# A change to a kernel

A Trainium2 kernel in raw Bass for eight cores. Each change is traced through the code before it is run; then its result is given, and at the end why.

## The inputs

From the reference program:

~~~python
kernel_name = 'mk_seq_postln_d1_jaxref_r4_c762b7'
~~~

The reference program's inputs, by name, type and shape, before any split over the cores:

~~~text
L0_attn_x: float32 [2, 2048, 256]
L0_attn_ln1_g: float32 [256]
L0_attn_ln1_b: float32 [256]
L0_attn_Wq: float32 [256, 1024]
L0_attn_Wk: float32 [256, 1024]
L0_attn_Wv: float32 [256, 1024]
L0_attn_Wo: float32 [1024, 256]
L0_attn_ln2_g: float32 [256]
L0_attn_ln2_b: float32 [256]
L0_attn_Wf1: float32 [256, 1024]
L0_attn_Wf2: float32 [1024, 256]
L0_ffn_q_w: float32 [256, 256]
L0_ffn_q_b: float32 [256]
L0_ffn_k_w: float32 [256, 128]
L0_ffn_k_b: float32 [128]
L0_ffn_v_w: float32 [256, 128]
L0_ffn_v_b: float32 [128]
L0_ffn_o_w: float32 [256, 256]
L0_ffn_o_b: float32 [256]
L0_ffn_router_w: float32 [256, 8]
L0_ffn_router_b: float32 [8]
L0_ffn_w1: float32 [8, 256, 512]
L0_ffn_b1: float32 [8, 512]
L0_ffn_w2: float32 [8, 512, 256]
L0_ffn_b2: float32 [8, 256]
~~~

## The kernel

This version passes the check below. Parts that the changes do not touch are left out, as marked.

~~~python
from contextlib import ExitStack
import concourse.bass as bass
from concourse import mybir
F32 = mybir.dt.float32
BF16 = mybir.dt.bfloat16
U32 = mybir.dt.uint32
F32R = mybir.dt.float32r
ACT = mybir.ActivationFunctionType
ALU = mybir.AluOpType
AX = mybir.AxisListType
P = 128
B, T, D = 2, 2048, 256
ST = 512
NT = ST // P
STEPS = T // ST
CORES = B * STEPS
DC = D // P
H = 16
DH = 64
# ... lines 20 to 22 left out
LAT = D // 2
KPH = LAT // H
VW = KPH + 1
PARTS = 3
E = 8
# ... lines 28 to 36 left out
class Steps:
    def __init__(self, sem):
        self.sem, self.n = sem, 0
    def mark(self, instruction):
        self.n += 1
        instruction.then_inc(self.sem, 1)
class Handover:
    def __init__(self, nc, ctx):
        def sem(name):
            return ctx.enter_context(nc.semaphore(name))
        self.feat_own = ctx.enter_context(nc.sbuf_tensor("feat_own", [P, DC, ST], F32))
        with (
            nc.sbuf_tensor("ks", [P, KEY_SETS, T], BF16) as self.ks,
            nc.sbuf_tensor("qs", [P, KEY_SETS, ST], BF16) as self.qs,
# ... lines 51 to 59 left out
        self.stack_ld = [sem(f"stack_ld{h}") for h in range(H)]
# ... lines 61 to 69 left out
def linear_attention_stage(nc, a, scratch, hand, ec):
    ctx = ExitStack()
    with ctx:
# ... lines 73 to 76 left out
        def sem(name):
            return ctx.enter_context(nc.semaphore(name))
        wk, wq, feat_own, ks, qs, v_all = hand.wk, hand.wq, hand.feat_own, hand.ks, hand.qs, hand.v_all
# ... lines 80 to 82 left out
        wo = sb("wo", [P, PAIRS, D])
# ... lines 84 to 92 left out
        x_norm = sb("x_norm", [P, NT, D])
        x = sb("x", [P, NT, D])
        xn = sb("xn", [P, NT, D])
        feat_parts = sb("feat_parts", [P, 2, DC, ST], F32R)
        stats = sb("stats", [P, NT, 6])
        meanvar = sb("meanvar", [P, NT, 2])
        var_eps = sb("var_eps", [P, NT])
        rstd = sb("rstd", [P, NT])
# ... lines 101 to 104 left out
        ex = sb("ex", [P, 2, ST])
        feat = ex
        qT = sb("qT", [P, PAIRS, ST])
        kT = sb("kT", [P, PAIRS, ST])
        work = sb("work", [P, 8, ST])
# ... lines 110 to 118 left out
        feat2_parts = sb("feat2_parts", [P, 2, DC, ST], F32R)
        hidden_parts = sb("hidden_parts", [P, 2, 2, ST], F32R)
        vt = sb("vt", [P, H, DH + 1])
        den = sb("den", [P, 2, 2, 4])
        state = sb("state", [P, PAIRS, 2, DH + 1])
        x1 = sb("x1", [P, NT, D])
        y = x1
        x3 = sb("x3", [P, NT, D])
        parts = [sb("parts", [P, PARTS, ST], BF16)[:, :, :], qT[:, 0:PARTS, 0:ST // 2].bitcast(BF16)]
# ... lines 128 to 180 left out
        FFN = [bank[:, 0:D] for bank in (NUM[0], NUM[1], U, TR)]
# ... lines 182 to 190 left out
        def _(sp):
            sp.dma_start(x_norm[:, 0:NT // 2, :], xs[:, 0:NT // 2, :]).then_inc(x_first_ld[0], 16)
            for i, name in enumerate(("L0_attn_Wk", "L0_attn_Wq")):
                sp.dma_start(staged(i), by_chunk(a[name])).then_inc(in_ld[i], 16)
            sp.wait_ge(small_ld, SMALL)
            sp.dma_start(wo[:, :, :], by_chunk(a["L0_attn_Wo"])).then_inc(w_ld, 16)
            for dst, name in ((kw, "L0_ffn_k_w"), (vw, "L0_ffn_v_w")):
                sp.dma_start(dst[:, :, :], by_chunk(a[name])).then_inc(w_ld, 16)
            q_cols = by_chunk(a["L0_ffn_q_w"]).rearrange("p c (h d) -> p c h d", h=H)
            for c in range(DC):
                sp.dma_start(qw[:, c, :].rearrange("p (h d) -> p h d", h=H), q_cols[:, c, :, 0:KPH]).then_inc(w_ld, 16)
            def store_values(g):
                sp.wait_ge(v2_taken, g + 1)
                sp.dma_start(scratch["v"][:, g * NT:(g + 1) * NT, :], vst[:, :, :]).then_inc(v_stored, 16)
            def store_keys(g):
                sp.dma_start(scratch["k"][:, :, g * ST:(g + 1) * ST], parts[0]).then_inc(parts_stored, 16)
            def load_keys(steps, cols):
                sp.wait_ge(parts_stored, 16 * steps)
                for h in range(KEY_SETS):
                    sp.wait_ge(hand.k_minus, h + 1)
                    done = hand.last_keys_ld if h == 0 and cols.start else hand.stack_ld[h]
                    sp.dma_start(key_rows(ks, h, cols), stacked_keys(scratch, h, cols)).then_inc(done, 16)
            for g in range(STEPS - 1):
                if g == STEPS - 2:
                    load_keys(g, slice(0, g * ST))
                store_values(g)
                sp.wait_ge(parts_ready, g + 1)
                store_keys(g)
            load_keys(STEPS - 1, slice((STEPS - 2) * ST, (STEPS - 1) * ST))
            sp.wait_ge(hand.q_clear, 1)
            for j in range(PARTS):
                sp.wait_ge(q_made, MADE[j])
                sp.dma_start(qs[j * PARTS * KPH:(j + 1) * PARTS * KPH, 0, :], parts[1][0:KPH, j, :].rearrange(
                    "d (o s) -> d o s", o=1).broadcast_to([KPH, PARTS, ST])).then_inc(hand.stack_ld[0], 16)
            for j in range(PARTS):
                sp.dma_start(scratch["q"][:, j, :, :], parts[1][:, j, :]).then_inc(hand.queries_stored, 16)
            sp.wait_ge(k_made, MADE[-1])
# ... lines 228 to 230 left out
        def _(pool):
# ... lines 232 to 237 left out
            def root(k, g):
                pool.wait_ge(var_ready[k], g + 1)
                pool.tensor_tensor(rstd[:, :], var_eps[:, :], minus_half[:, :], ALU.pow).then_inc(rstd_ready[k], 1)
# ... lines 241 to 251 left out
            def split_late(i, w, name):
                src = by_chunk(a[name])
                n = w.shape[2] // 2
                for half in range(2):
                    rows = slice(half * n, half * n + n)
                    stage = x3[:, :, :].rearrange("p t d -> p (t d)").rearrange("p (c k) -> p c k", c=n)
                    pool.dma_start(stage, src[:, rows, :]).then_inc(late_ld, 16)
                    loaded.n += 16
                    pool.wait_ge(late_ld, loaded.n)
                    for k in range(2):
                        part = (slice(None), slice(k * 512, k * 512 + 512)) if n == 1 else (slice(2 * k, 2 * k + 2), slice(None))
                        high, low = (w[:, m, rows, :][:, part[0], part[1]] for m in range(2))
# ... lines 264 to 269 left out
            def add_input(g):
                pool.wait_ge(norm_ready[1], g * NT + NT)
                pool.tensor_tensor(x1[:, :, :], x1[:, :, :], x[:, :, :], ALU.add).then_inc(skip_ready, 1)
                pool.wait_ge(skip_ready, g + 1)
            def clear_stacks():
                pool.wait_ge(rstd_ready[2], STEPS - 1)
                pool.wait_ge(k_full, STEPS * PAIRS)
                for h in range(KEY_SETS):
                    pool.memset(ks[64:ROWS, h, :].bitcast(F32), TWO_MINUS_ONES).then_inc(hand.k_minus, 1)
                pool.wait_ge(hand.k_minus, KEY_SETS)
                pool.wait_ge(q_full, STEPS * PAIRS)
                pool.memset(qs[64:ROWS, :, :].bitcast(F32), 0.0).then_inc(hand.q_clear, 1)
# ... lines 282 to 284 left out
            def body(g, first, last):
# ... lines 286 to 288 left out
                if first:
                    for i, (w, name) in enumerate(((wv, "L0_attn_Wv"), (wf1, "L0_attn_Wf1"), (wf2, "L0_attn_Wf2"))):
                        split_late(i, w, name)
                if not first:
# ... lines 293 to 299 left out
                root1(1, slice(0, NT - 1), 2 * g + 1)
                root1(1, slice(NT - 1, NT), 2 * g + 2)
# ... lines 302 to 310 left out
            root1(2, slice(0, NT - 1), STEPS)
            root1(2, slice(NT - 1, NT), STEPS + 1)
        W_ALL = 16 * 5
        @block.vector
        def _(v):
            own = Steps(dve)
            def split_input(i, half):
                w = (wk, wq)[i]
                cols = slice(512 * half, 512 * half + 512)
# ... lines 320 to 326 left out
            def split_feat(g, c):
# ... lines 328 to 330 left out
                own.mark(v.tensor_copy(feat_parts[:, 0, c, :], feat[:, c, :]))
                v.wait_ge(dve, own.n)
                v.tensor_tensor(feat_parts[:, 1, c, :], feat[:, c, :], feat_parts[:, 0, c, :], ALU.subtract).then_inc(feat_split, 1)
            def statistics(k, g, src):
                for t in range(NT):
                    if k == 0 and g == 0 and t % 2 == 0:
                        v.wait_ge(x_first_ld[t // 2], 16)
                    own.mark(v.bn_stats(stats[:, t, :], src(t)))
                v.wait_ge(dve, own.n)
                for t in range(NT):
                    own.mark(v.bn_aggr(meanvar[:, t, :], stats[:, t, :]))
                v.wait_ge(dve, own.n)
                v.tensor_scalar(var_eps[:, :], meanvar[:, :, 1], EPS_LN, None, ALU.add).then_inc(var_ready[k], 1)
            def normalise(k, g, src, dst):
                v.wait_ge(rstd_ready[k], g + 1)
                for t in range(NT):
                    v.tensor_scalar(dst[:, t, :], src(t), meanvar[:, t, 0:1], rstd[:, t:t + 1],
                                    ALU.subtract, ALU.mult).then_inc(norm_ready[k], 1)
            def statistics1(k, tiles, source, counts):
                for t in tiles:
                    v.wait_ge(source, counts(t))
                    own.mark(v.bn_stats(stats1[:, t, :], y_tile(t)))
                v.wait_ge(dve, own.n)
                for t in tiles:
                    own.mark(v.bn_aggr(meanvar1[:, t, :], stats1[:, t, :]))
                v.wait_ge(dve, own.n)
                cols = slice(tiles[0], tiles[-1] + 1)
                v.tensor_scalar(var_eps1[:, cols], meanvar1[:, cols, 1], EPS_LN, None, ALU.add).then_inc(var_ready[k], 1)
            def residual_statistics(g, tiles):
                statistics1(1, tiles, u_taken, lambda t: g * U_USES + (3 * t + 3 if t < NT - 1 else U_USES))
            def normalise1(k, tiles, done):
                v.wait_ge(rstd_ready[k], done)
                for t in tiles:
                    v.tensor_scalar(x3[:, t, :], y_tile(t), meanvar1[:, t, 0:1], rstd1[:, t:t + 1],
                                    ALU.subtract, ALU.mult).then_inc(norm_ready[k], 1)
            def phi_keys(g, n):
                v.wait_ge(k_exp, g * PAIRS + n + 1)
                v.scalar_tensor_tensor(kT[:, n, :], Z[n % 4][:, :], 0.0, ex[:, n % 2, :], ALU.max, ALU.add).then_inc(k_phi, 1)
            def phi_queries(g, n):
                v.wait_ge(q_exp, g * PAIRS + n + 1)
                v.scalar_tensor_tensor(qT[:, n, :], query_bank(g, n)[:, :], 0.0, ex[:, n % 2, :], ALU.max, ALU.add).then_inc(q_phi, 1)
            def mask(g, ch, q):
# ... lines 373 to 375 left out
                v.tensor_tensor(att[:, 8 * (q // 2) + q % 2:8 * (q // 2) + 8:2, :], KQ[q % 2][:, :].rearrange("p (h s) -> p h s", h=4),
                                causal[:, :].rearrange("p (o s) -> p o s", o=1).broadcast_to([P, 4, P]), ALU.mult).then_inc(masked, 1)
            def update(g, ch, half, use):
                v.wait_ge(u_full, g * U_USES + use + 1)
                pairs = slice(4 * half, 4 * half + 4)
                for o in range(2):
                    rows = slice(o * DH, (o + 1) * DH)
                    add = v.tensor_tensor(state[rows, pairs, o, :], state[rows, pairs, o, :],
                                          U[rows, 0:4 * (DH + 1)].rearrange("p (i w) -> p i w", i=4), ALU.add)
                add.then_inc(u_taken, 1)
            def divide(g, ch, half):
# ... lines 387 to 392 left out
                own.mark(v.tensor_scalar(den[:, half, :, :], outs[:, :, :, DH], EPS_DEN, None, ALU.max))
                v.wait_ge(dve, own.n)
                own.mark(v.reciprocal(den[:, half, :, :], den[:, half, :, :]))
                v.wait_ge(dve, own.n)
                v.tensor_tensor(o_rows[half].rearrange("p (b h d) -> p b h d", b=2, h=4), outs[:, :, :, 0:DH],
                                den[:, half, :, :].rearrange("p b (h w) -> p b h w", w=1).broadcast_to([P, 2, 4, DH]),
                                ALU.mult).then_inc(o_ready, 1)
            def residual(g, ch, use):
# ... lines 401 to 403 left out
                v.tensor_tensor(x1[:, ch, :], U[:, 0:D], x[:, ch, :], ALU.add).then_inc(u_taken, 1)
            def next_values(g):
# ... lines 406 to 408 left out
                v.tensor_tensor(vst[:, :, :], (LAST_V if g == STEPS - 1 else V2)[:, :].rearrange("p (t n) -> p t n", t=NT),
                                vb[:, :].rearrange("p (o n) -> p o n", o=1).broadcast_to([P, NT, LAT]), ALU.add).then_inc(v2_taken, 1)
            def split_first(g):
# ... lines 412 to 414 left out
                own.mark(v.tensor_copy(parts[0][:, 0, :], proj[:, 0, :]))
                v.wait_ge(dve, own.n)
                own.mark(v.tensor_tensor(rest[:, 0, :], proj[:, 0, :], parts[0][:, 0, :], ALU.subtract))
            def split_others(g):
                v.wait_ge(dve, own.n)
                own.mark(v.tensor_copy(parts[0][:, 1, :], rest[:, 0, :]))
# ... lines 421 to 431 left out
            def keep_own(g):
                v.wait_ge(norm_taken[2], g * DC + DC)
                mine = own_step[:, g:g + 1]
                if g == 0:
                    v.tensor_scalar(feat_own[:, :, :], feat3[:, :, :], mine, None, ALU.mult).then_inc(own_added, 1)
                else:
                    v.wait_ge(own_added, g)
                    v.scalar_tensor_tensor(feat_own[:, :, :], feat3[:, :, :], mine, feat_own[:, :, :],
                                           ALU.mult, ALU.add).then_inc(own_added, 1)
            def split_feat2(g):
                for c in range(DC):
                    v.wait_ge(norm_taken[1], g * DC + c + 1)
                    own.mark(v.tensor_copy(feat2_parts[:, 0, c, :], feat2[:, c, :]))
# ... lines 445 to 447 left out
            def split_hidden(g, j):
# ... lines 449 to 452 left out
                own.mark(v.tensor_copy(high, gelu[j % 3]))
# ... lines 454 to 460 left out
            def add_feed_forward(g):
                v.wait_ge(skip_ready, g + 1)
                for t in range(NT):
                    v.wait_ge(ffn_full, g * NT + t + 1)
                    v.tensor_tensor(y[:, t, :], FFN[t], x1[:, t, :], ALU.add).then_inc(ffn_taken, 1)
# ... lines 466 to 468 left out
            def body(g, first, last):
                for n in range(PAIRS):
                    phi_queries(g, n)
                    if n == 1 and not first:
                        add_feed_forward(g - 1)
                    if n == 3 and not first:
                        statistics(2, g - 1, y_tile)
                if first:
                    v.wait_ge(made, 5)
                for ch in range(NT):
# ... lines 479 to 482 left out
                    if ch == 1 and not first:
# ... lines 484 to 486 left out
                    if ch == 2 + first and not last:
# ... lines 488 to 492 left out
                    if ch == 1 + first and not last:
                        v.wait_ge(x_norm_ld, g * 16 + 16)
                        statistics(0, g + 1, x_tile)
                    if ch == NT - 1 and not first:
# ... lines 497 to 509 left out
                    if ch == NT - 1:
                        if first:
# ... lines 512 to 515 left out
                if not first and not last:
# ... lines 517 to 531 left out
                else:
                    for n in range(K_EARLY, PAIRS):
                        phi_keys(g + 1, n)
                        if n == PAIRS - 3 and not first:
                            split_first(g - 1)
                        if n == PAIRS - 2 and not first:
# ... lines 538 to 567 left out
            v.tensor_scalar(qw[:, :, :], qw[:, :, :], own_step[:, STEPS - 1:STEPS], None, ALU.mult).then_inc(own_scaled, 1)
# ... lines 569 to 572 left out
            v.scalar_tensor_tensor(feat_own[:, :, :], feat3[:, :, :], own_step[:, STEPS - 1:STEPS], feat_own[:, :, :],
                                   ALU.mult, ALU.add).then_inc(own_added, 1)
# ... lines 575 to 581 left out
        def _(s):
# ... lines 583 to 587 left out
            s.dma_start(qb[:, :], a["L0_ffn_q_b"].rearrange("(h e d) -> h e d", h=H, e=2)[:, 0, :]
# ... lines 589 to 591 left out
            s.dma_start(vb[:, :], a["L0_ffn_v_b"].rearrange("(o n) -> o n", o=1).broadcast_to([P, LAT])).then_inc(small_ld, 16)
# ... lines 593 to 625 left out
            def body(g, first, last):
# ... lines 627 to 632 left out
                for ch in range(NT):
# ... lines 634 to 643 left out
                    for half in range(2):
                        if ch == NT - 2 and not first:
# ... lines 646 to 652 left out
                if not first:
# ... lines 654 to 679 left out
        def _(pe):
            def turn(blocks, full, into=TR):
                for i, block_in in enumerate(blocks):
# ... lines 683 to 694 left out
            def split_project(dst, lhs, rhs, full):
                products = [(c, i, j) for c in range(DC) for i, j in ((0, 0), (0, 1), (1, 0))]
                for k, (c, i, j) in enumerate(products):
# ... lines 698 to 742 left out
            def scores(g, ch, half):
# ... lines 744 to 747 left out
                for i in range(4):
                    pair = 4 * half + i
                    for o in range(2):
                        rows = slice(o * DH, (o + 1) * DH)
                        last = pe.matmul(KQ[o][:, i * P:(i + 1) * P], kT[rows, pair, ch * P:(ch + 1) * P],
                                         qT[rows, pair, ch * P:(ch + 1) * P], start=True, stop=True)
# ... lines 754 to 804 left out
            def attention_out(g, ch, use):
# ... lines 806 to 809 left out
                project(U[:, 0:D], lambda c: oT[:, c, :], lambda c: wo[:, c, :], u_full, PAIRS)
# ... lines 811 to 845 left out
            def body(g, first, last):
                for n in range(0 if first else 2, PAIRS):
                    query_projection(g, n)
                for ch in range(NT):
                    def turn_another(c):
                        if c == 0:
                            pe.wait_ge(keys_taken, g * 8 + 2 * ch + 2)
                        if ch == NT - 2 and not first:
# ... lines 854 to 881 left out
                if not first and not last:
# ... lines 883 to 886 left out
                if not first:
                    next_keys(g - 1, g * 8 + 8)
                attention_out(g, NT - 1, 3 * NT - 1)
                if not last:
                    pe.wait_ge(v_taken, g * 8 + 8)
                    if not first:
# ... lines 893 to 902 left out
                def hidden(j):
                    if j == 0:
                        pe.wait_ge(feat2_split, g * DC + DC)
                        if first:
# ... lines 907 to 918 left out
                def hidden_out(j):
# ... lines 920 to 924 left out
                    for t in range(NT):
                        for k, (h, w) in enumerate(((0, 0), (0, 1), (1, 0))):
# ... lines 927 to 957 left out
TG = 1
GROUPS = H // TG
KEY_TILES = T // P
STACK = PARTS * PARTS * KPH
ROWS = 96
UNITS = 2 * NT
RAWS = 2 * UNITS
LEAD = TG * RAWS + 8
VM = 32
PARTIALS = P // VM
QUADS = KEY_TILES // PARTIALS
KEY_SETS = 4
FIRST_AFTER, AFTER = 1, 3
FOUR = 4
LATE_HEADS = 2
# ... lines 973 to 978 stand in the diff
def place_of(unit):
    g, u = divmod(unit, UNITS)
    if g == 0:
        half, tile = divmod(u, NT)
    else:
# ... lines 984 to 987 left out
class ExpertConstants:
    def __init__(self, nc, ctx):
        def sb(name, shape, dt=F32):
            return ctx.enter_context(nc.sbuf_tensor(name, shape, dt))
        self.ow, self.rw = sb("ow", [P, D]), sb("rw", [P, DC, E])
        self.ob, self.b1 = sb("ob", [P, DC]), sb("b1", [P, E, EC])
        self.rb, self.b2 = sb("rb", [P, NT, E]), sb("b2", [E, D])
        self.ident = sb("c_ident", [P, P])
        self.iota_i, self.iota = sb("iota_i", [P, E], mybir.dt.int32), sb("iota", [P, E])
# ... lines 997 to 1000 left out
def experts_constants(pool, a, ec):
# ... lines 1002 to 1008 left out
    for t in range(NT):
        pool.dma_start(ec.rb[:, t, :], a["L0_ffn_router_b"].rearrange("(o n) -> o n", o=1).broadcast_to([P, E])).then_inc(ec.ld, 16)
    identity_matrix(pool, ec.ident[:, :], ec.made)
    pool.iota(ec.iota_i[:, :], pattern=[[1, E]], base=0, channel_multiplier=0).then_inc(ec.made, 1)
# ... lines 1013 to 1015 left out
def softmax_attention_stage(nc, a, scratch, w1, w2, ec, hand):
    ctx = ExitStack()
    with ctx:
# ... lines 1019 to 1022 left out
        def sem(name):
            return ctx.enter_context(nc.semaphore(name))
        identb = sb("identb", [P, P], BF16)
        qs, ks, v_all = hand.qs, hand.ks, hand.v_all
        w_in = sb("w_in", [P, 2, FOUR, 512])
        v_in = w_in[:, 1, :, :].rearrange("p i (c n) -> p (i c) n", n=LAT)
        pt = sb("pt", [P, 2 * PARTIALS, ST])
        tops = sb("tops", [P, 2, NT, 2])
        top, rest = sb("top", [P, 2, NT]), sb("rest", [P, NT])
# ... lines 1032 to 1039 stand in the diff
        S1 = [ps(f"raw{i}", [P, 1024]) for i in range(2)]
        S2 = [ps(f"shifted{i}", [P, 512]) for i in range(2)]
        AV = ps("av", [P, 512])
        TR = ps("turned_tops", [PARTS * TG * NT, P], BF16)
        LAST_SUM = [S1[0][:, i * 512:i * 512 + NT * VW].rearrange("p (t w) -> p t w", t=NT) for i in range(LATE_HEADS)]
        LAST_TURNED = S1[1][P - LAST:P, 0:ST]
        def score_bank(r):
            if r < TAIL:
                return S2[r % 2][:, :]
            return (S2[0][:, :], S2[1][:, :], S1[1][:, 0:512], S1[1][:, 512:1024])[r % 4]
        stack_ld = hand.stack_ld
        shift_ld = [sem(f"shift_ld{i}") for i in range(2)]
        av_stored = [sem(f"av_stored{i}") for i in range(2)]
        w_ld = [sem(f"b_w_ld{i}") for i in range(2)]
        tops_max, tops_split = sem("tops_max"), sem("tops_split")
        w_split = sem("w_split")
        b_made, av_clear = sem("b_made"), sem("av_clear")
        v_ld, v_set = sem("v_ld"), hand.v_set
        raw_full, raw_taken = sem("raw_full"), sem("raw_taken")
# ... lines 1059 to 1065 stand in the diff
        def stack_loads(h):
            return 16 * (1 + PARTS if h == 0 else 4 if h < KEY_SETS else 2)
        @block.sync
        def _(sp):
            def load_stack(h):
                if h >= KEY_SETS:
                    sp.wait_ge(shifted_full, (h - KEY_SETS + 1) * KEY_TILES)
                if h:
                    sp.dma_start(query_rows(qs, h), scratch["q"][h].rearrange("j d s -> (j d) s").rearrange("r (o s) -> r o s", o=1)
                                 .broadcast_to([PARTS * KPH, PARTS, ST])).then_inc(stack_ld[h], 16)
                cols = slice(0 if h >= KEY_SETS else (STEPS - 1) * ST, T)
                sp.dma_start(key_rows(ks, h, cols), stacked_keys(scratch, h, cols)).then_inc(stack_ld[h] if h else hand.last_keys_ld, 16)
            def load_shift(g):
                sp.wait_ge(rows_ready, g + 1)
                sp.dma_start(qs[STACK:STACK + PARTS, g % KEY_SETS, :].rearrange("r (q s) -> r q s", s=P),
                             top_rows[:, g % 2, :]).then_inc(shift_ld[g % 2], 16)
            def store_output(h):
                sp.wait_ge(av_taken, h + 1)
                for q in range(PARTIALS):
                    sp.dma_start(scratch["av"][h, :, q, :], av_out[q * VM:q * VM + VW, h % 2, :]).then_inc(av_stored[h % 2], 16)
            sp.wait_ge(hand.parts_stored, 16 * STEPS)
            for h in range(KEY_SETS):
                if h == 1:
                    sp.wait_ge(hand.queries_stored, 16 * PARTS)
                load_stack(h)
            load_shift(0)
            for h in range(H):
                if h % TG == TG - 1 and h // TG + 1 < GROUPS:
                    load_shift(h // TG + 1)
                if h < EARLY_HEADS:
# ... lines 1096 to 1107 stand in the diff
            pool.wait_ge(b_made, 1)
            pool.affine_select(out=identb[:, :], in_=identb[:, :], compare_op=ALU.not_equal, fill=1.0, base=0,
                               pattern=[[-1, P]], channel_multiplier=1).then_inc(b_made, 1)
            pool.wait_ge(hand.v_stored, 16 * STEPS)
            pool.dma_start(v_in, scratch["v"]).then_inc(v_ld, 16)
            pool.wait_ge(v_set, 1)
            pool.wait_ge(v_ld, 16)
            pool.tensor_copy(v_all[:, :, :, 0:KPH].rearrange("p c h d -> p (c h) d"),
                             v_in.rearrange("p c (h d) -> p (c h) d", d=KPH)).then_inc(v_set, 1)
            def load_weights(e):
                if e >= 2:
                    pool.wait_ge(w_split, (e - 1) * 2 * FOUR)
                pool.dma_start(w_in[:, e % 2, 0:2, :], a["L0_ffn_w1"][e].rearrange("(c p) n -> p c n", p=P)).then_inc(w_ld[e % 2], 16)
                pool.dma_start(w_in[:, e % 2, 2:4, :].rearrange("p i (j d) -> p (i j) d", d=D),
                               a["L0_ffn_w2"][e].rearrange("(j p) d -> p j d", p=P)).then_inc(w_ld[e % 2], 16)
            def split_weights(e):
                if e < E - 1:
                    load_weights(e + 1)
                pool.wait_ge(w_ld[e % 2], 32 * (e // 2 + 1))
                for u in range(FOUR):
                    w = w1[:, e, u, :, :] if u < 2 else w2[:, e, u - 2, :, :]
                    pool.tensor_copy(w[:, 0, :], w_in[:, e % 2, u, :]).then_inc(w_split, 1)
                    pool.wait_ge(w_split, (e * FOUR + u) * 2 + 1)
                    pool.tensor_tensor(w[:, 1, :], w_in[:, e % 2, u, :], w[:, 0, :], ALU.subtract).then_inc(w_split, 1)
            def split_tops(g):
                pool.wait_ge(tops_max, g + 1)
                if g:
                    pool.wait_ge(tops_turned, g)
                pool.tensor_copy(top_parts[:, 0, :], top[:, g % 2, :]).then_inc(tops_split, 1)
                pool.wait_ge(tops_split, 3 * g + 1)
                pool.tensor_tensor(rest[:, :], top[:, g % 2, :], top_parts[:, 0, :], ALU.subtract).then_inc(tops_split, 1)
                pool.wait_ge(tops_split, 3 * g + 2)
# ... lines 1140 to 1145 stand in the diff
                    pool.wait_ge(v_set, 2)
                elif g == 1:
# ... lines 1148 to 1160 stand in the diff
            own = Steps(dve)
            def maxima(u):
                g, tile, half = place_of(u)
                v.wait_ge(raw_full, u + 1)
                v.tensor_reduce(tops[:, g % 2, tile, half:half + 1], S1[u % 2][:, :], axis=AX.X, op=ALU.max)\
                 .then_inc(raw_taken, 1)
            def larger_tops(g):
                v.wait_ge(raw_taken, (g + 1) * TG * UNITS)
                if g >= 2:
                    v.wait_ge(tops_ready, g - 1)
                v.tensor_tensor(top[:, g % 2, :], tops[:, g % 2, :, 0], tops[:, g % 2, :, 1], ALU.max).then_inc(tops_max, 1)
            def take_rows(g):
                v.wait_ge(tops_turned, g + 1)
                if g >= 2:
# ... lines 1175 to 1189 stand in the diff
                own.mark(v.memset(ec.ao[P - LAST:P, :], 0.0))
                own.mark(v.memset(last_out[:, :, :], 0.0))
                own.mark(v.tensor_tensor(pick[:, :], ec.ident[:, 0:VW], ec.ident[:, VM:VM + VW], ALU.add))
                for q in range(2, PARTIALS):
                    v.wait_ge(dve, own.n)
                    done = v.tensor_tensor(pick[:, :], pick[:, :], ec.ident[:, q * VM:q * VM + VW], ALU.add)
                    if q < PARTIALS - 1:
                        own.mark(done)
                done.then_inc(pick_ready, 1)
            def last_outputs():
                for i in range(LATE_HEADS):
                    v.wait_ge(last_full, i + 1)
                    own.mark(v.reciprocal(last_den[:, i, :, :], LAST_SUM[i][:, :, KPH:VW]))
                    v.wait_ge(dve, own.n)
                    cols = slice(LAST - (LATE_HEADS - i) * KPH, LAST - (LATE_HEADS - 1 - i) * KPH)
                    v.tensor_tensor(last_out[:, :, cols], LAST_SUM[i][:, :, 0:KPH],
                                    last_den[:, i, :, :].broadcast_to([P, NT, KPH]), ALU.mult).then_inc(last_ready, 1)
                v.wait_ge(last_turned, 1)
                v.wait_ge(dve, own.n)
                v.tensor_tensor(ec.ao[P - LAST:P, :], ec.ao[P - LAST:P, :], LAST_TURNED, ALU.add)
            for g in range(GROUPS):
                first = g * TG * UNITS
                for u in range(after(g - 1) if g else 0, TG * UNITS):
                    maxima(first + u)
                larger_tops(g)
                if g < GROUPS - 1:
                    for u in range(after(g)):
                        maxima(first + TG * UNITS + u)
# ... lines 1218 to 1222 left out
        def _(s):
            def take_output(h):
                s.wait_ge(av_quad, (h + 1) * QUADS)
                if h >= 2:
                    s.wait_ge(av_stored[h % 2], h // 2 * 16 * PARTIALS)
                s.activation(av_out[:, h % 2, :], AV[:, :], ACT.Copy).then_inc(av_taken, 1)
            s.wait_ge(hand.v_stored, 16 * STEPS)
            for r in range(H * KEY_TILES):
                s.wait_ge(shifted_full, r + 1)
                if r >= 2 * PARTIALS:
                    s.wait_ge(av_quad, r // PARTIALS - 1)
                s.activation(pt[:, r % (2 * PARTIALS), :], score_bank(r), ACT.Exp, scale=KPH ** -0.5).then_inc(exp_done, 1)
                if r % KEY_TILES == PARTIALS - 1 and r >= KEY_TILES:
                    take_output(r // KEY_TILES - 1)
            take_output(H - 1)
        @block.tensor
        def _(pe):
            def raw(k):
                if k >= H * RAWS:
# ... lines 1242 to 1251 left out
                last = pe.matmul(S1[unit % 2][:, part * 512:(part + 1) * 512], qs[0:ROWS, h % KEY_SETS, tile * P:(tile + 1) * P],
                                 ks[0:ROWS, h % KEY_SETS, quarter * 512:(quarter + 1) * 512], start=True, stop=True)
                if part:
                    last.then_inc(raw_full, 1)
            def turn_tops(g):
                pe.wait_ge(tops_ready, g + 1)
# ... lines 1258 to 1262 left out
            def raw_and_turn(k):
                raw(k)
                g, at = divmod(k, TG * RAWS)
                if 0 < g <= GROUPS and at == 2 * after(g - 1) - 1:
                    turn_tops(g - 1)
            def shifted(r):
                h, c = divmod(r, KEY_TILES)
# ... lines 1270 to 1272 left out
                if r >= TAIL + 4:
                    pe.wait_ge(exp_done, r - 3)
                elif r >= TAIL + 2:
                    pe.wait_ge(raw_taken, H * UNITS)
                elif r >= 2:
                    pe.wait_ge(exp_done, r - 1)
                pe.matmul(score_bank(r), ks[0:ROWS, h % KEY_SETS, c * P:(c + 1) * P], qs[0:ROWS, h % KEY_SETS, :],
                          start=True, stop=True).then_inc(shifted_full, 1)
            def weigh(k):
# ... lines 1282 to 1284 left out
                for q in range(PARTIALS):
                    r = k * PARTIALS + q
                    pe.wait_ge(exp_done, r + 1)
                    last = pe.matmul(AV[q * VM:q * VM + VW, :], v_all[:, quad * PARTIALS + q, h, :],
                                     pt[:, r % (2 * PARTIALS), :], start=(quad == 0), stop=(quad == QUADS - 1))
# ... lines 1290 to 1292 left out
            for k in range(H * QUADS):
                at = k * PARTIALS
# ... lines 1295 to 1310 left out
            def sum_last(i):
                h = EARLY_HEADS + i
                if i == 0:
                    pe.wait_ge(pick_ready, 1)
                    pe.wait_ge(raw_taken, H * UNITS)
                pe.wait_ge(av_taken, h + 1)
# ... lines 1317 to 1329 stand in the diff
        def sb(name, shape, dt=F32):
            return ctx.enter_context(nc.sbuf_tensor(name, shape, dt))
        def bank(name):
            return ctx.enter_context(nc.psum_tensor(name, [P, 512], F32))
        def sem(name):
            return ctx.enter_context(nc.semaphore(name))
# ... lines 1336 to 1338 left out
        moe, res = sb("moe", [P, NT, D]), sb("res", [P, NT, D])
        feat_own = hand.feat_own
        twice = sb("twice", [P, NT, D])
        mlaT = sb("mlaT", [P, DC, ST])
        mla_parts = sb("mla_parts", [P, 2, DC, ST], F32R)
        logits = sb("logits", [P, NT, E])
        probs = sb("probs", [P, NT, E])
        small = sb("small", [P, NT])
        weight_sum = sb("weight_sum", [P, NT])
        best = sb("best", [P, NT, 8])
        best_at = sb("best_at", [P, NT, 8], U32)
        at_f = sb("at_f", [P, NT, 2])
        weight = sb("weight", [P, NT, 2])
        chosen = sb("chosen", [P, 2, NT, E])
        comb = sb("comb", [P, NT, E])
        combT = sb("combT", [E, ST])
        gelu = sb("gelu", [P, 2, ST])
        h1 = hand.h1
        stats = sb("c_stats", [P, NT, 6])
        meanvar = sb("c_meanvar", [P, NT, 2])
        var_eps, rstd = sb("c_var_eps", [P, NT]), sb("c_rstd", [P, NT])
        A = [bank("h1_0"), bank("h1_1")]
        H2 = [bank(f"h2_{t}") for t in range(NT)]
# ... lines 1362 to 1370 left out
        own_turned, own_taken = sem("own_turned"), sem("own_taken")
        dve = sem("c_dve")
        A_USES, H2_USES = DC + E * EC, (E + 1) * NT
# ... lines 1374 to 1379 left out
        def _(pool):
            for t in range(NT):
                pool.wait_ge(var_ready, t + 1)
                pool.tensor_tensor(rstd[:, t:t + 1], var_eps[:, t:t + 1], minus_half[:, :], ALU.pow).then_inc(rstd_ready, 1)
        @block.sync
        def _(sp):
            outs = out.rearrange("(n p) d -> p n d", p=P)
            for t in range(NT):
                sp.wait_ge(res_ready, t + 1)
                sp.dma_start(outs[:, t, :], res[:, t, :]).then_inc(out_stored, 16)
            sp.wait_ge(out_stored, 16 * NT)
        @block.vector
        def _(v):
            own = Steps(dve)
            def step(instruction):
                own.mark(instruction)
                v.wait_ge(dve, own.n)
            def by_expert(column):
                return column.rearrange("p (t o) -> p t o", o=1).broadcast_to([P, NT, E])
            def split(high, low, src, done):
                step(v.tensor_copy(high, src))
                v.tensor_tensor(low, src, high, ALU.subtract).then_inc(done, 1)
            def split_mla():
                for c in range(DC):
                    v.wait_ge(acc_taken, c + 1)
                    split(mla_parts[:, 0, c, :], mla_parts[:, 1, c, :], mlaT[:, c, :], mla_split)
            def split_hidden(e, j):
# ... lines 1407 to 1409 left out
                split(h1[:, e % 2, 0, j, :], h1[:, e % 2, 1, j, :], gelu[:, j % 2, :], h1_split)
            def route():
                v.wait_ge(logits_full, 1)
                step(v.tensor_tensor(logits[:, :, :], R[:, 0:NT * E].rearrange("p (t e) -> p t e", t=NT), rb[:, :, :], ALU.add))
                step(v.tensor_reduce(small[:, :], logits[:, :, :], axis=AX.X, op=ALU.max))
                v.tensor_tensor(logits[:, :, :], logits[:, :, :], by_expert(small[:, :]), ALU.subtract).then_inc(logits_ready, 1)
                v.wait_ge(exp_ready, 1)
                step(v.tensor_reduce(small[:, :], probs[:, :, :], axis=AX.X, op=ALU.add))
                step(v.reciprocal(small[:, :], small[:, :]))
                own.mark(v.tensor_tensor(probs[:, :, :], probs[:, :, :], by_expert(small[:, :]), ALU.mult))
                v.wait_ge(dve, own.n)
                for t in range(NT):
                    own.mark(v.max(best[:, t, :], probs[:, t, :]))
                v.wait_ge(dve, own.n)
                for t in range(NT):
                    own.mark(v.max_index(best_at[:, t, :], best[:, t, :], probs[:, t, :]))
                step(v.tensor_tensor(weight_sum[:, :], best[:, :, 0], best[:, :, 1], ALU.add))
                step(v.tensor_scalar(weight_sum[:, :], weight_sum[:, :], 1e-8, None, ALU.add))
# ... lines 1428 to 1434 stand in the diff
                        own.mark(v.tensor_scalar(chosen[:, k, t, :], iota[:, :], at_f[:, t, k:k + 1], weight[:, t, k:k + 1],
                                                 ALU.is_equal, ALU.mult))
                v.wait_ge(dve, own.n)
# ... lines 1438 to 1443 stand in the diff
                use = h2_use(e) + t
                if use >= NT:
                    v.wait_ge(h2_taken, use - NT + 1)
                v.wait_ge(h2_full, use + 1)
# ... lines 1448 to 1454 stand in the diff
                i.then_inc(h2_taken, 1)
            def weights():
# ... lines 1457 to 1469 stand in the diff
            weights()
            for e in range(E):
                for j in range(EC):
                    split_hidden(e, j)
                if e == BIAS_AT - 1:
                    v.wait_ge(combT_full, 1)
                    v.tensor_copy(combT[:, :], CT[0:E, :]).then_inc(combT_ready, 1)
                if e == BIAS_AT + 1:
# ... lines 1478 to 1484 stand in the diff
                if t:
                    normalise(t - 1)
            normalise(NT - 1)
        @block.scalar
        def _(s):
            for c in range(DC):
# ... lines 1491 to 1494 left out
            for i in range(NT // 2):
                s.wait_ge(own_turned, i + 1)
                s.activation(twice[:, 2 * i:2 * i + 2, :].rearrange("p t d -> p (t d)"), H2[i][:, :], ACT.Copy, scale=2.0)\
                 .then_inc(own_taken, 1)
            for e in range(E):
# ... lines 1500 to 1502 left out
                    if chunk >= 2:
                        s.wait_ge(h1_split, chunk - 1)
                    s.activation(gelu[:, j % 2, :], A[j % 2][:, :], ACT.Gelu, bias=b1[:, e, j:j + 1]).then_inc(acc_taken, 1)
        @block.tensor
        def _(pe):
# ... lines 1508 to 1513 stand in the diff
                        last = pe.matmul(R[:, t * E:(t + 1) * E], mlaT[:, c, t * P:(t + 1) * P], rw[:, c, :],
                                         start=(c == 0), stop=(c == DC - 1))
                last.then_inc(logits_full, 1)
            def turn_own():
                for t in range(NT):
                    for c in range(DC):
                        last = pe.transpose(H2[t // 2][:, (t % 2) * D + c * P:(t % 2) * D + (c + 1) * P],
                                            feat_own[:, c, t * P:(t + 1) * P], ident[:, :])
                    if t % 2:
                        last.then_inc(own_turned, 1)
            def hidden(e):
                for j in range(EC):
                    pe.wait_ge(acc_taken, DC + e * EC + j - 1)
                    for c in range(DC):
                        if e == 0 and j == 0:
                            pe.wait_ge(mla_split, c + 1)
                        for i, (w, m) in enumerate(PRODUCTS):
# ... lines 1531 to 1536 left out
            def turn_weights():
                pe.wait_ge(comb_ready, 1)
                for t in range(NT):
                    last = pe.transpose(CT[0:E, t * P:(t + 1) * P], comb[:, t, :], ident[:, :])
                last.then_inc(combT_full, 1)
            def second_biases():
                pe.wait_ge(combT_ready, 1)
                for t in range(NT):
                    free_h2(h2_use(None) + t)
                    pe.matmul(H2[t][:, 0:D], combT[:, t * P:(t + 1) * P], b2[:, :], start=True, stop=True).then_inc(h2_full, 1)
            def expert_out(e):
                pe.wait_ge(h1_split, (e + 1) * EC)
                if e == 0:
                    pe.wait_ge(own_taken, NT // 2)
                for t in range(NT):
                    free_h2(h2_use(e) + t)
                    for j in range(EC):
                        for i, (h, w) in enumerate(PRODUCTS):
                            last = pe.matmul(H2[t][:, 0:D], h1[:, e % 2, h, j, t * P:(t + 1) * P],
# ... lines 1556 to 1562 stand in the diff
                hidden(e)
                expert_out(e - 1)
                if e == BIAS_AT - 1:
                    turn_weights()
                if e == BIAS_AT:
                    second_biases()
            expert_out(E - 1)
def post_ln_block(nc, a, out):
    scratch = {
        "k": nc.dram_tensor("k_parts", [LAT, PARTS, T], BF16).ap(),
        "v": nc.dram_tensor("v_scratch", [P, T // P, LAT], F32).ap(),
        "av": nc.dram_tensor("av_scratch", [H, VW, PARTIALS, ST], F32).ap(),
        "q": nc.dram_tensor("q_parts", [H, PARTS, KPH, ST], BF16).ap(),
    }
    with ExitStack() as kept:
        hand = Handover(nc, kept)
        ec = ExpertConstants(nc, kept)
        linear_attention_stage(nc, a, scratch, hand, ec)
        with (
            nc.sbuf_tensor("w1", [P, E, DC, 2, EF], F32R) as w1,
            nc.sbuf_tensor("w2", [P, E, 2, 2, EF], F32R) as w2,
            nc.sbuf_tensor("ao", [LAT, ST], F32) as ao,
        ):
            ec.ao = ao
            softmax_attention_stage(nc, a, scratch, w1, w2, ec, hand)
            experts_stage(nc, scratch, ec, hand, w1, w2, out)
# ... lines 1589 to 1591 left out
def kernel(**inputs):
# ... lines 1593 to 1599 left out
    aps["L0_attn_x"] = nc.dram_tensor("in_x", [T, D], F32, kind="ExternalInput").ap()
    aps["own_step"] = nc.dram_tensor("in_own_step", [P, STEPS], F32, kind="ExternalInput").ap()
    out = nc.dram_tensor("out", [ST, D], F32, kind="ExternalOutput").ap()
# ... lines 1603 to 1605 left out
    for core in range(CORES):
        batch, step = divmod(core, STEPS)
        own_step = np.zeros((P, STEPS), np.float32)
        own_step[:, step] = 1.0
        in_maps.append({**weights, "in_x": np.ascontiguousarray(x[batch]), "in_own_step": own_step})
    r = run_bass_kernel_spmd(nc, in_maps, core_ids=list(range(CORES)))
    return np.concatenate([r.results[core]["out"] for core in range(CORES)]).reshape(B, T, D)
~~~

## The check

Each version is built for the chip and then run in the instruction-level simulator with its race detector on. The run must end, and the outputs must be finite and agree with the reference within bounds. A version can fail by a data race, a semaphore race, a deadlock, NaN or inf, wrong values, a read of memory that it has not written, or a refusal by the build. The simulator fills memory that was never written with NaN and refuses most reads of bytes that still belong to an earlier tile.

## Change 1, to the kernel above

~~~diff
--- before.py
+++ after.py
@@ -973,6 +973,8 @@
 EARLY_HEADS = H - LATE_HEADS
 EARLY = EARLY_HEADS * KPH
 LAST = 32
+EARLY_GROUPS = (0, 8), (8, 12), (12, EARLY_HEADS)
+LOADED_BEHIND = 11, 13
 GROWTH = 8
 TAIL = H * KEY_TILES - LEAD - GROWTH + PARTIALS
 TWO_MINUS_ONES = -(1 + 0xBF80 / 2 ** 23)
@@ -1032,8 +1034,7 @@
         top_parts = sb("top_parts", [P, PARTS, TG * NT], BF16)
         top_rows = sb("top_rows", [PARTS * TG * NT, 2, P], BF16)
         av_out = sb("av_out", [P, 2, ST])
-        den = ks[:, 0:2, :].bitcast(F32).rearrange("p i (c s) -> p (i c) s", s=ST)[0:EARLY, :, :]
-        num = w_in[0:EARLY, 0, :, :]
+        num, den = w_in[0:EARLY, 0, :, :], w_in[0:EARLY, 1, :, :]
         pick = sb("pick", [P, VW])
         last_den = sb("last_den", [P, LATE_HEADS, NT, 1])
         last_out = sb("last_out", [P, NT, LAST])
@@ -1059,7 +1060,7 @@
         tops_ready, tops_turned, rows_ready = sem("tops_ready"), sem("tops_turned"), sem("rows_ready")
         shifted_full, exp_done = sem("shifted_full"), sem("exp_done")
         av_quad, av_taken = sem("av_quad"), sem("av_taken")
-        num_ld, den_ld, num_added = sem("num_ld"), sem("den_ld"), sem("num_added")
+        early_ld, early_added = sem("early_ld"), sem("early_added")
         pick_ready, last_full, last_ready, last_turned = (sem(n) for n in ("pick_ready", "last_full", "last_ready", "last_turned"))
         dve = sem("b_dve")
         block = ctx.enter_context(nc.Block())
@@ -1096,12 +1097,6 @@
                     store_output(h)
                 if h + KEY_SETS < H:
                     load_stack(h + KEY_SETS)
-            for i, stored in enumerate(av_stored):
-                sp.wait_ge(stored, 16 * PARTIALS * len(range(i, EARLY_HEADS, 2)))
-            sp.wait_ge(shifted_full, (H - KEY_SETS + 2) * KEY_TILES)
-            sp.dma_start(den, scratch["av"][0:EARLY_HEADS, KPH:VW, :, :].broadcast_to([EARLY_HEADS, KPH, PARTIALS, ST])).then_inc(den_ld, 16)
-            sp.wait_ge(w_split, E * 2 * FOUR)
-            sp.dma_start(num, scratch["av"][0:EARLY_HEADS, 0:KPH, :, :]).then_inc(num_ld, 16)
         @block.gpsimd
         def _(pool):
             pool.memset(identb[:, :], 0.0).then_inc(b_made, 1)
@@ -1140,6 +1135,26 @@
                 pool.tensor_copy(top_parts[:, 1, :], rest[:, :]).then_inc(tops_split, 1)
                 pool.wait_ge(tops_split, 3 * g + 3)
                 pool.tensor_tensor(top_parts[:, 2, :], rest[:, :], top_parts[:, 1, :], ALU.subtract).then_inc(tops_ready, 1)
+            def load_outputs(i):
+                first, end = EARLY_GROUPS[i]
+                pool.wait_ge(w_split, E * 2 * FOUR)
+                for parity, stored in enumerate(av_stored):
+                    pool.wait_ge(stored, 16 * PARTIALS * len(range(parity, end, 2)))
+                rows = slice(first * KPH, end * KPH)
+                pool.dma_start(den[rows, :, :], scratch["av"][first:end, KPH:VW, :, :]
+                               .broadcast_to([end - first, KPH, PARTIALS, ST])).then_inc(early_ld, 16)
+                pool.dma_start(num[rows, :, :], scratch["av"][first:end, 0:KPH, :, :]).then_inc(early_ld, 16)
+            def add_outputs(i, split):
+                pool.wait_ge(tops_ready, split)
+                first, end = EARLY_GROUPS[i]
+                rows = slice(first * KPH, end * KPH)
+                pool.wait_ge(early_ld, 32 * (i + 1))
+                for n, sums in enumerate((den, num)):
+                    for k in range(2):
+                        pool.tensor_tensor(sums[rows, k, :], sums[rows, k, :], sums[rows, k + 2, :], ALU.add).then_inc(early_added, 1)
+                        pool.wait_ge(early_added, 6 * i + 3 * n + k + 1)
+                    pool.tensor_tensor(sums[rows, 0, :], sums[rows, 0, :], sums[rows, 1, :], ALU.add).then_inc(early_added, 1)
+                    pool.wait_ge(early_added, 6 * i + 3 * n + 3)
             for g in range(GROUPS):
                 split_tops(g)
                 if g == 0:
@@ -1148,13 +1163,14 @@
                     load_weights(0)
                 elif g < 2 + E:
                     split_weights(g - 2)
+                if g in LOADED_BEHIND:
+                    load_outputs(LOADED_BEHIND.index(g))
+                if g - 1 in LOADED_BEHIND:
+                    add_outputs(LOADED_BEHIND.index(g - 1), g + 1)
+            load_outputs(len(EARLY_GROUPS) - 1)
+            add_outputs(len(EARLY_GROUPS) - 1, GROUPS)
             pool.wait_ge(ec.made, 5)
             pool.wait_ge(ec.ld, ec.LD)
-            pool.wait_ge(num_ld, 16)
-            for i in range(2):
-                pool.tensor_tensor(num[:, i, :], num[:, i, :], num[:, i + 2, :], ALU.add).then_inc(num_added, 1)
-            pool.wait_ge(num_added, 2)
-            pool.tensor_tensor(num[:, 0, :], num[:, 0, :], num[:, 1, :], ALU.add).then_inc(num_added, 1)
         @block.vector
         def _(v):
             v.memset(AV[:, :], 0.0).then_inc(av_clear, 1)
@@ -1175,15 +1191,9 @@
                     v.wait_ge(shift_ld[g % 2], g // 2 * 16)
                 v.tensor_copy(top_rows[:, g % 2, :], TR[:, :]).then_inc(rows_ready, 1)
             def early_outputs():
-                v.wait_ge(den_ld, 16)
-                for i in range(2):
-                    own.mark(v.tensor_tensor(den[:, i, :], den[:, i, :], den[:, i + 2, :], ALU.add))
-                v.wait_ge(dve, own.n)
-                own.mark(v.tensor_tensor(den[:, 0, :], den[:, 0, :], den[:, 1, :], ALU.add))
-                v.wait_ge(dve, own.n)
+                v.wait_ge(early_added, 6 * len(EARLY_GROUPS))
                 own.mark(v.reciprocal(den[:, 0, :], den[:, 0, :]))
                 v.wait_ge(dve, own.n)
-                v.wait_ge(num_added, 3)
                 own.mark(v.tensor_tensor(ec.ao[0:EARLY, :], num[:, 0, :], den[:, 0, :], ALU.mult))
             def prepare_last():
                 v.wait_ge(ec.made, 5)
@@ -1317,13 +1327,21 @@
                 for t in range(NT):
                     last = pe.matmul(LAST_SUM[i][:, t, :], av_out[:, h % 2, t * P:(t + 1) * P], pick[:, :], start=True, stop=True)
                 last.then_inc(last_full, 1)
+            def keep_busy(n):
+                pe.wait_ge(exp_done, H * KEY_TILES)
+                for _ in range(n):
+                    pe.matmul(S2[1][:, :], ks[0:ROWS, (H - 1) % KEY_SETS, 0:P], qs[0:ROWS, (H - 1) % KEY_SETS, :],
+                              start=True, stop=True)
             sum_last(0)
             weigh(H * QUADS - 1)
+            keep_busy(4)
             sum_last(1)
+            keep_busy(9)
             pe.wait_ge(last_ready, LATE_HEADS)
             for t in range(NT):
                 last = pe.matmul(LAST_TURNED[:, t * P:(t + 1) * P], last_out[:, t, :], ec.ident[:, :], start=True, stop=True)
             last.then_inc(last_turned, 1)
+            keep_busy(6)
 def experts_stage(nc, scratch, ec, hand, w1, w2, out):
     ctx = ExitStack()
     with ctx:
@@ -1428,7 +1446,7 @@
                 own.mark(v.tensor_copy(at_f[:, :, :], best_at[:, :, 0:2]))
                 step(v.reciprocal(weight_sum[:, :], weight_sum[:, :]))
                 for k in range(2):
-                    own.mark(v.tensor_tensor(weight[:, :, k], best[:, :, k], weight_sum[:, :], ALU.mult))
+                    own.mark(v.scalar_tensor_tensor(weight[:, :, k], best[:, :, k], 0.3, weight_sum[:, :], ALU.mult, ALU.mult))
                 v.wait_ge(dve, own.n)
                 for t in range(NT):
                     for k in range(2):
@@ -1438,6 +1456,7 @@
             def combine(e):
                 if e == 0:
                     v.wait_ge(comb_ready, 1)
+                    v.wait_ge(own_taken, NT // 2)
                 for t in range(NT):
                     combine_tile(e, t)
             def combine_tile(e, t):
@@ -1448,7 +1467,8 @@
                 if e is None:
                     i = v.tensor_tensor(moe[:, t, :], H2[t][:, 0:D], moe[:, t, :], ALU.add)
                 elif e == 0:
-                    i = v.tensor_scalar(moe[:, t, :], H2[t][:, 0:D], comb[:, t, 0:1], None, ALU.mult)
+                    i = v.scalar_tensor_tensor(moe[:, t, :], H2[t][:, 0:D], comb[:, t, 0:1], twice[:, t, :],
+                                               ALU.mult, ALU.add)
                 else:
                     i = v.scalar_tensor_tensor(moe[:, t, :], H2[t][:, 0:D], comb[:, t, e:e + 1], moe[:, t, :],
                                                ALU.mult, ALU.add)
@@ -1457,13 +1477,12 @@
                 v.tensor_tensor(comb[:, :, :], chosen[:, 0, :, :], chosen[:, 1, :, :], ALU.add).then_inc(comb_ready, 1)
             def statistics(t):
                 v.wait_ge(h2_taken, H2_USES - NT + t + 1)
-                step(v.scalar_tensor_tensor(res[:, t, :], moe[:, t, :], 0.3, twice[:, t, :], ALU.mult, ALU.add))
-                step(v.bn_stats(stats[:, t, :], res[:, t, :]))
+                step(v.bn_stats(stats[:, t, :], moe[:, t, :]))
                 step(v.bn_aggr(meanvar[:, t, :], stats[:, t, :]))
                 v.tensor_scalar(var_eps[:, t:t + 1], meanvar[:, t, 1:2], EPS_LN, None, ALU.add).then_inc(var_ready, 1)
             def normalise(t):
                 v.wait_ge(rstd_ready, t + 1)
-                v.tensor_scalar(res[:, t, :], res[:, t, :], meanvar[:, t, 0:1], rstd[:, t:t + 1],
+                v.tensor_scalar(res[:, t, :], moe[:, t, :], meanvar[:, t, 0:1], rstd[:, t:t + 1],
                                 ALU.subtract, ALU.mult).then_inc(res_ready, 1)
             split_mla()
             route()
@@ -1478,7 +1497,6 @@
                     combine(None)
                 if e >= 1:
                     combine(e - 1)
-            v.wait_ge(own_taken, NT // 2)
             for t in range(NT):
                 combine_tile(E - 1, t)
                 statistics(t)
@@ -1508,6 +1526,7 @@
             def front():
                 for c in range(DC):
                     pe.matmul(A[c][:, :], ow[:, c * P:(c + 1) * P], aoT[:, :], start=True, stop=True).then_inc(acc_full, 1)
+                turn_own()
                 pe.wait_ge(acc_taken, DC)
                 for t in range(NT):
                     for c in range(DC):
@@ -1556,7 +1575,6 @@
                                              w2[:, e, j // 2, w, (j % 2) * D:(j % 2 + 1) * D],
                                              start=(j == 0 and i == 0), stop=(j == EC - 1 and i == len(PRODUCTS) - 1))
                     last.then_inc(h2_full, 1)
-            turn_own()
             front()
             hidden(0)
             for e in range(1, E):
~~~

### Trace

1. The hunks in order.
- New constants: `EARLY_GROUPS` = (0,8), (8,12), (12,14) and `LOADED_BEHIND` = 11, 13.
- `den` moves from `ks` sets 0 and 1 to `w_in[0:112, 1]`; `num` stays at `w_in[0:112, 0]`.
- Semaphores `num_ld`, `den_ld`, `num_added` become `early_ld`, `early_added`.
- The sync queue loses both loads and their waits.
- Pool gains `load_outputs` and `add_outputs`, called at g = 11 to 14 and after the loop. Its old num sums go.
- `early_outputs` keeps only the reciprocal and the product.
- PE gains `keep_busy`, which writes `S2[1]`.
- Experts: the 0.3 moves into `weight`; `twice` is added at e == 0 with the `own_taken` wait; statistics read `moe`; `normalise` goes from `moe` to `res`; `turn_own` moves into `front`.

2. Shapes. KPH = 8, so the groups are rows 0:64, 64:96 and 96:112, disjoint and covering all 112. They start on partitions 0, 64 and 96. `den[rows]` is [64,4,512] for i = 0, and the source `[8,1,4,512]` broadcasts to `[8,8,4,512]`, the same row order as the old 14-head form. Issued from Pool it is a plain fp32 copy with no cast. The Pool adds work on fp32 SBUF at equal partitions, which that engine may do.

3. Is `w_in` still in use when the DMAs write it? `split_weights(g - 2)` runs for g = 2..9, experts 0..7. Each makes 8 increments of `w_split`, 64 in all. `load_outputs` waits `w_split` for `E * 2 * FOUR` = 64, so the last subtract has read its half. The last weight DMAs were waited on through `w_ld` before those reads. `v_in` also lies in half 1; its copy is closed by `pool.wait_ge(v_set, 2)` at g = 0. Both halves are free.

4. Are the scratch rows stored? For i = 0, parities 0 and 1 each wait 64 * 4 = 256: heads 0,2,4,6 and 1,3,5,7. For i = 1, `range(0,12,2)` and `range(1,12,2)` give 6 each, 384. For i = 2 it is 448 each. Each head adds four DMAs of 16, 64.

5. Could head 8's increments meet the wait for 256 while a DMA of head 6 is in flight? `take_output(8)` first waits `av_stored[0]` for 8 // 2 * 64 = 256. Only then comes `av_taken`, and only then `store_output(8)`. Head 9 waits 256 on parity 1, heads 12 and 13 wait 384, and head 14 waits 448 and is not stored. No threshold can be met by a later head.

6. Can Pool's new wait at g = 11 deadlock? Head 7 is taken after exp r = 8*16 + 3 = 131. Head 8's shift needs `tops_ready` 9; Pool has delivered 12 by then. `split_tops(11)` itself needed raw k up to 191, which with a lead of 24 to 32 puts PE around r = 160. Nothing loops back to Pool.

7. The tighter one is g = 13, waiting for head 11, taken after r = 12*16 + 3 = 195. Pool has given `tops_ready` 14. At r = 195, raws reach about k = 227 with the largest lead, 24 + 8. `turn_tops(13)` comes in group 14 and needs `tops_ready` 14: present. `turn_tops(14)`, which would need the blocked `split_tops(14)`, falls in group 15, k >= 240, so r is at least 208. Vector's `larger_tops(14)` wants 13. Sync reaches `store_output(11)` through `load_shift(12)`, which needs `split_tops(12)` only, and `load_stack(14)`, which needs `shifted_full` 176. The interleaving lines 1295 to 1310 are left out, but `LEAD` and `GROWTH` bound the lead, and the margin is over ten tiles. It closes.

8. Counts in the adds. At g = 12 `add_outputs(0, 13)` waits `early_ld` 32; load 1 is issued only at g = 13. At g = 14 the wait is 64, and load 2 comes after the loop, wait 96. `early_added` waits for i = 0 are 1, 2, 3, 4, 5, 6; i = 1 starts at 7; i = 2 ends at 12 + 3 + 3 = 18. Every Pool add waits on its predecessor, which satisfies the Trainium skill's GPSIMD page that program order is no barrier between Q7 cores. `pool.wait_ge(tops_ready, split)` is met by Pool's own `split_tops`, 13 and 15, then 16. Vector waits 18, so it sees all rows summed. The arithmetic is unchanged: 0+2, 1+3, then their sum.

9. Removed sync waits: the `shifted_full` wait protected `ks` under the old `den`, and nothing is written there now. The `w_split` and `av_stored` waits reappear on Pool.

10. `keep_busy` reads `ks` and `qs` set 3, head 15's data, which no later load replaces: `load_stack` stops at head 15. It writes `S2[1]` after `exp_done` 256, so every exp has read its score bank. `LAST_SUM` lies in `S1[0]`, `LAST_TURNED` in `S1[1]`, `AV` in its own bank. Thus `start=True` clears only `S2[1]`. Operands are BF16, K = 96, N = 512, one bank.

11. The trailing `keep_busy(6)` has no increment. Might stage three overwrite what it reads? The final Vector add into `ec.ao` likewise has no increment, and `front` reads it as `aoT` with no printed wait, so the block's end has to complete outstanding work for the passing kernel to be ordered. The same end covers these matmuls. Also PE completes matmuls in program order by the Trainium skill's TensorE page, so later PE banks follow them. This is the least directly shown point.

12. `turn_own` inside `front`: two A matmuls with `acc_full`, then transposes into `H2[0]` and `H2[1]`, then the wait `acc_taken` 2. ScalarE empties A first and then waits `own_turned`, so there is no cycle. `expert_out(0)` still waits `own_taken` 2 before writing H2.

13. Combination at e = 0: `H2[t]` is the one PSUM input, `comb` a pointer scalar, `twice` in SBUF, all from partition 0. `twice` is complete because `own_taken` is waited for NT // 2 = 2. The first `moe` write is this one: PE's loop starts at e = 1 and must meet `BIAS_AT - 1`, so `BIAS_AT` >= 2 and `combine(None)` comes later.

14. Values: `weight` = 0.3 * best / sum, so `comb` and `combT` both carry 0.3, and the bias product is scaled as well. The sum is twice + 0.3 * (experts + biases), as before within rounding.

15. Tail: `statistics(t)` waits `h2_taken` 36 - 4 + t + 1 = 33 + t, the count of the last combine of tile t. `bn_stats` and `bn_aggr` are stepped. `normalise` waits `rstd_ready`, reads the finished `moe` tile and writes `res`, which the store awaits through `res_ready`.

16. Weighing: no fault follows from the printed lines. The riskiest new access is Pool's early load of `scratch["av"]` in mid-loop; `take_output`'s `av_stored` wait and the lead of at most 32 close it. Second are the unsignalled trailing matmuls, covered by the block's end. The forecast is a pass.

Verdict before the run: it passes the check (chance of passing: 87 in 100).

### Result

The version passed the check. It also gave the right result on a Trainium2 chip.

## Why change 1 passed

A near version failed with a data race:

~~~text
RaceCondition: Serialization hazard (Pool instruction with Q7 core 4 reading SBUF partitions 64-79 then Pool instruction with Q7 core 0 reading SBUF partitions 64-79): the earlier instruction is Pool instruction #242 and engine Pool is only synchronized with Pool instructions through #241 when the current instruction issues; two Q7 cores both reading, or both writing, the same 16 SBUF partitions at the same time can corrupt data and hang the Pool engine (seen on trn2 hardware). Make the Pool engine wait for the earlier instruction's completion before it issues the current one.
Earlier instruction:
[cut]
~~~

From that version to this one:

~~~diff
--- before.py
+++ after.py
@@ -1145,5 +1145,6 @@
                                .broadcast_to([end - first, KPH, PARTIALS, ST])).then_inc(early_ld, 16)
                 pool.dma_start(num[rows, :, :], scratch["av"][first:end, 0:KPH, :, :]).then_inc(early_ld, 16)
-            def add_outputs(i):
+            def add_outputs(i, split):
+                pool.wait_ge(tops_ready, split)
                 first, end = EARLY_GROUPS[i]
                 rows = slice(first * KPH, end * KPH)
@@ -1166,7 +1167,7 @@
                     load_outputs(LOADED_BEHIND.index(g))
                 if g - 1 in LOADED_BEHIND:
-                    add_outputs(LOADED_BEHIND.index(g - 1))
+                    add_outputs(LOADED_BEHIND.index(g - 1), g + 1)
             load_outputs(len(EARLY_GROUPS) - 1)
-            add_outputs(len(EARLY_GROUPS) - 1)
+            add_outputs(len(EARLY_GROUPS) - 1, GROUPS)
             pool.wait_ge(ec.made, 5)
             pool.wait_ge(ec.ld, ec.LD)
~~~

The easiest place to break is the first add of each `add_outputs` call, against the last Pool compute instruction before it.

`split_tops(g)` ends with a full-height `tensor_tensor` on `top_parts[:, 2, :]`. It starts at partition 0, so core 4 serves partitions 64-79. At g = 14 the next Pool compute instruction is in `add_outputs(1, 15)`. Its operands are `den[rows]` with `rows` = 64:96, so its cores count from 64 and core 0 serves 64-79.

The near version had no `pool.wait_ge(tops_ready, split)`. Its other wait, `early_ld`, counts DMAs and says nothing about the earlier Pool instruction. The message names exactly core 4, then core 0, on 64-79. The text shows only #242 and no source line, but only group (8, 12) starts at partition 64, and inside a call each later add waits for the one before it, so the first add of this call is the one reported.

The added wait asks for 15, which is reached only when the last instruction of `split_tops(14)` completes. Group (12, 14) starts at 96 and had the same exposure (core 6, then core 0), closed by `GROUPS` = 16. Group (0, 8) starts at 0, where both maps agree. Inside a call, each add is followed by an `early_added` wait, which also covers the return to `split_tops(15)`.

The rule comes from the message and the settled start-partition count; the skill's GPSIMD page adds that consecutive Pool instructions are no barrier.

The trace in hindsight. Step 8 came nearest. It cites the rule that program order is no barrier between Q7 cores and counts `tops_ready` 13, 15 and 16 correctly. However, it tests only that the wait "is met". It does not say what the wait orders.

Step 2 notes the starts 0, 64 and 96 but draws no consequence for which core serves 64-79, and step 16 ranks the scratch load as the riskiest access instead. The right outcome therefore lacks its deciding reason.

Step 7 leaned on the left-out interleaving lines, step 11 on the left-out binding of `aoT` and on the block's end, and step 12 partly on left-out ScalarE lines. The pass settles, in the simulator, the deadlock doubt of steps 6 and 7 and the trailing matmuls of step 11. The correct chip run agrees with it.

To carry over. When Pool work on a slice starting at partition 64 or 96 is placed after Pool work starting at 0, check for a wait that shows the earlier Pool instruction complete (its own completion semaphore or that of a later Pool compute instruction), or an explicit drain; here the wait on the DMA semaphore `early_ld` does not replace it.
